# A change to a kernel

A Trainium2 kernel in raw Bass. Each change is traced through the code before it is run; then its result is given, and at the end why.

## The inputs

From the reference program:

~~~python
kernel_name = 'mk_conv_seq_d2_conv_nchw192_r2_618e9b'
~~~

The reference program's inputs, by name, type and shape:

~~~text
x: float32 [4, 96, 32, 32]
L0_conv_gamma: float32 [96]
L0_conv_beta: float32 [96]
L0_conv_W_in: float32 [96, 384]
L0_conv_conv_w: float32 [192, 4]
L0_conv_conv_b: float32 [192]
L0_conv_W_xproj: float32 [192, 38]
L0_conv_W_dt: float32 [6, 192]
L0_conv_b_dt: float32 [192]
L0_conv_A_log: float32 [192, 16]
L0_conv_D: float32 [192]
L0_conv_W_out: float32 [192, 96]
L1_conv_bn_gamma: float32 [96]
L1_conv_bn_beta: float32 [96]
L1_conv_qkv_w: float32 [288, 96]
L1_conv_qkv_b: float32 [288]
L1_conv_dm_w: float32 [49, 32, 7, 7]
L1_conv_dm_b: float32 [49]
L1_conv_rel_bias: float32 [49, 6]
L1_conv_proj_w: float32 [96, 96]
L1_conv_proj_b: float32 [96]
L1_conv_c1_w: float32 [384, 96]
L1_conv_c1_b: float32 [384]
L1_conv_c2_w: float32 [96, 384]
L1_conv_c2_b: float32 [96]
~~~

## The kernel

This version passes the check below. Parts that the changes do not touch are left out, as marked.

~~~python
from contextlib import ExitStack
import concourse.bass as bass
from concourse import mybir
import numpy as np
F32 = mybir.dt.float32
BF16 = mybir.dt.bfloat16
ALU = mybir.AluOpType
ACT = mybir.ActivationFunctionType
AX = mybir.AxisListType
B, C, H, W = 4, 96, 32, 32
L = H * W
HALF = L // 2
E_IN, N_ST, RANK, TAPS = 192, 16, 6, 4
# ... lines 14 to 18 left out
ROWS = 3 * 2 * N_ST + RANK
LOADS = [4, 7, 12, 8]
HEADS, HD, WIN = 6, 16, 7
# ... lines 22 to 28 stand in the diff
HH = HP // 2
# ... lines 30 to 42 stand in the diff
def cols(th, n=HALF):
    return slice(th * n, (th + 1) * n)
TILE_ORDER = [("L", 0, 0), ("L", 1, 0), ("H", 0, 0), ("L", 0, 1), ("L", 1, 1), ("H", 0, 1),
              ("L", 2, 0), ("H", 1, 0), ("L", 3, 0), ("L", 2, 1), ("H", 1, 1), ("L", 3, 1)]
# ... lines 47 to 73 left out
DONE_AT = {p[1:]: p[0] + STEPS.get(p[1], 1) for p in PLAN}
# ... lines 75 to 79 left out
def tile_rows(t, b):
    return slice(0, E_LO) if TILE_ORDER[t][0] == "L" else slice(E_HI * (b % 2), E_HI * (b % 2) + E_HI)
def seq_slot(b, d):
    return 2 * (b % 2) + d
def tile_seqs(t):
    kind, i, d = TILE_ORDER[t]
# ... lines 86 to 92 stand in the diff
        def ps(name, shape):
            return ctx.enter_context(nc.psum_tensor(name, shape, F32))
        def sem(name):
            return ctx.enter_context(nc.semaphore(name))
# ... lines 97 to 99 left out
        w_dt = sb("w_dt", [ROWS, E_IN])
        w_out = sb("w_out", [128, 2, C])
# ... lines 102 to 107 stand in the diff
        xn = sb("xn", [C, B, PAD + L + PAD])
        var = sb("var", [C, L])
        t3, t4 = sb("t3", [128, L]), sb("t4", [128, L])
        conv_w_rows = t3[0:C, 0:TAPS * E_IN].rearrange("p (j e) -> p j e", j=TAPS)
        w_in = t3[0:C, TAPS * E_IN:(TAPS + 1) * E_IN]
# ... lines 113 to 128 left out
        loaded = [sem(f"loaded{i}") for i in range(4)]
# ... lines 130 to 144 left out
        soft_act = sem("soft_act")
        soft = sem("soft")
# ... lines 147 to 152 left out
        bu_done = sem("bu_done")
# ... lines 154 to 159 left out
        def J(*job):
            return JOBS.index(job) + 1
        def bank(*job):
            return f_ps[:, J(*job) % 2, :]
        def left(eng, n):
            same = [j for j in JOBS[:n] if (j[0] == "out") == (JOBS[n - 1][0] == "out")]
            eng.wait_ge(left_dve if JOBS[n - 1][0] == "out" else left_act, len(same))
# ... lines 167 to 171 left out
        def _(sp):
# ... lines 173 to 191 left out
            for group, done in zip(groups, loaded):
                for dst, src in group:
                    sp.dma_start(dst, src).then_inc(done, 16)
            for k in range(UNITS):
                tile, n = divmod(k, N_ST)
                if n == 0:
                    for b, d in tile_seqs(tile):
                        sp.wait_ge(c_stored[seq_slot(b, d)], 16 * (b // 2 + 1))
                if k >= C_RING:
                    sp.wait_ge(hc_done, k - C_RING + 1)
                kind, i, d = TILE_ORDER[tile]
# ... lines 203 to 213 left out
        def _(pe):
# ... lines 215 to 227 left out
            def conv_job(tile, th, j):
                kind, i, d = TILE_ORDER[tile]
                s = (2 * PAD - j if d else j) + th * HALF
                out = bank("conv", tile, th)
                if j == 0:
                    free(J("conv", tile, th))
                    pe.wait_ge(normalised, (i if kind == "L" else 2 * i + 1) + 1)
# ... lines 235 to 243 left out
            def xp_job(b, d, th, part):
                out = bank("xp", b, d, th)[0:ROWS, :]
                low, high = tile_of("L", b, d), tile_of("H", b // 2, d)
                if part == 0:
                    free(J("xp", b, d, th))
                    pe.wait_ge(xr_ready, CONVS.index(low) + 1)
                    pe.matmul(out, w_x[:, 0, :], xr_of(low)[:, cols(th)], start=True, stop=False)
                else:
                    pe.wait_ge(xr_ready, CONVS.index(high) + 1)
# ... lines 253 to 296 left out
            def spread_b(k):
# ... lines 298 to 300 left out
                if n == 0:
                    for s in tile_seqs(tile):
                        pe.wait_ge(st_done, SEQS.index(s) + 1)
# ... lines 304 to 330 left out
            pe.wait_ge(loaded[0], 16 * LOADS[0])
            for name, b in FIRST[0:4]:
                if name == "cen" and b == 1:
                    pe.wait_ge(loaded[1], 16 * LOADS[1])
# ... lines 335 to 341 left out
            pe.wait_ge(loaded[2], 16 * LOADS[2])
# ... lines 343 to 352 left out
            pe.wait_ge(loaded[3], 16 * LOADS[3])
# ... lines 354 to 363 left out
        def _(act):
            def leave(job, out, src, func=ACT.Identity, **kw):
                act.wait_ge(job_done, J(*job))
                nc.scalar.activation(out, src, func, **kw).then_inc(left_act, 1)
            def xi(b, s):
                return xn[:, b, PAD + s.start:PAD + s.stop]
            def center_left(b, th):
# ... lines 371 to 376 left out
                nc.scalar.activation(var[:, cols(th)], xi(b, cols(th)), ACT.Square).then_inc(squared, 1)
# ... lines 378 to 382 left out
            def affine(b):
                act.wait_ge(scaled, b + 1)
                nc.scalar.activation(xi(b, cols(0, L)), xi(b, cols(0, L)), ACT.Identity, scale=norm[:, 0:1],
                                     bias=norm[:, 1:2]).then_inc(normalised, 1)
            def conv_left(tile, th):
# ... lines 388 to 397 left out
                leave(("conv", tile, th), xr_of(tile)[:, cols(th)], bank("conv", tile, th),
                      bias=conv_b[:, kind_of(tile):kind_of(tile) + 1])
# ... lines 400 to 402 left out
            def xp_left(b, d, th):
                slot = seq_slot(b, d)
                if b >= 2 and th == 0:
                    act.wait_ge(c_stored[slot], 16)
                    act.wait_ge(st_done, SEQS.index((b - 2, d)) + 1)
                    act.wait_ge(job_done, J("dt", tile_of("H", 0, d), 1))
                leave(("xp", b, d, th), dbc[:, slot, cols(th)], bank("xp", b, d, th)[0:ROWS, :], ACT.Copy)
                if th == 1:
                    left(act, J("xp", b, d, 1))
                    act.dma_start(c_d[2 * b + d], dbc[N_ST:2 * N_ST, slot, :]).then_inc(c_stored[slot], 16)
                    if b >= 2:
                        act.wait_ge(spread, N_ST * (tile_of("H", 0, d) + 1))
# ... lines 415 to 421 left out
                nc.scalar.activation(mid[0:32, :], dbc[0:32, slot, :], ACT.Copy).then_inc(st_mid, 1)
            def dt_left(tile, th):
# ... lines 424 to 430 stand in the diff
                nc.scalar.activation(dt[:, tile % 2, cols(th)], bank("dt", tile, th), ACT.Relu,
                                     bias=b_dt[:, kind:kind + 1])
                nc.scalar.activation(t3[:, cols(th)], bank("dt", tile, th), ACT.Abs, bias=b_dt[:, kind:kind + 1])\
                    .then_inc(left_act, 1)
# ... lines 435 to 442 stand in the diff
                leave(("z", g, th), z[:, cols(th)], bank("z", g, th))
                if th == 1:
                    left(act, J("z", g, 1))
                    nc.scalar.activation(z[:, :], z[:, :], ACT.Silu).then_inc(z_ready, 1)
            def front(k):
                for at, name, *job in PLAN:
                    done = DONE_AT[(name, *job)]
# ... lines 450 to 467 left out
                    if done == k and name == "z":
                        z_left(*job)
            def decay(k):
                if k >= UNITS:
# ... lines 472 to 478 stand in the diff
                                     scale=a_neg[:, kind_of(tile), n:n + 1]).then_inc(exp_done, 1)
            def copy_y(k):
                tile, n = divmod(k - SUM_LAG, N_ST)
                if n == 0 and 0 < tile <= N_TILES and TILE_ORDER[tile - 1][2] == 0:
                    g = 3 * ((tile - 1) // 6) + (tile - 1) % 3
                    act.wait_ge(summed, N_ST * tile)
                    if g >= 3:
                        for b, _ in tile_seqs(group_tiles(g - 3)[0]):
                            act.wait_ge(job_done, J("out", g - 3, b, 1))
                    nc.scalar.activation(y[:, g % 3, :], y_ps[:, :], ACT.Copy).then_inc(y_copied, 1)
            act.wait_ge(loaded[0], 16 * LOADS[0])
# ... lines 490 to 501 left out
            act.wait_ge(loaded[2], 16 * LOADS[2])
# ... lines 503 to 527 left out
        def scale_norm(engine, eng, b):
            eng.wait_ge(inverse, b + 1)
            engine.tensor_tensor(xn[:, b, PAD:PAD + L], xn[:, b, PAD:PAD + L], var[:, :], ALU.mult)\
                .then_inc(scaled, 1)
        def rest(engine, eng, i):
            b, d = SEQS[i]
            slot = seq_slot(b, d)
            eng.wait_ge(st_high, i + 1)
            eng.wait_ge(c_stored[slot], 16 * (b // 2 + 1))
            engine.tensor_tensor(dbc[0:96, slot, :], dbc[0:96, slot, :], st[:, slot, :], ALU.subtract)\
                .then_inc(st_rest, 1)
        def lowest(engine, eng, i):
            slot = seq_slot(*SEQS[i])
# ... lines 541 to 569 stand in the diff
                    done = DONE_AT[(name, *job)]
                    if name == "xp" and job[2] == 1:
                        if done + 1 == k:
                            rest(nc.gpsimd, pool, SEQS.index(tuple(job[0:2])))
# ... lines 574 to 581 stand in the diff
                            soft_more(nc.gpsimd, pool, job[0])
                        if done + 4 == k:
                            soft_sum(nc.gpsimd, pool, job[0])
                        if done + 5 == k:
# ... lines 586 to 601 left out
        def _(dve):
            def add_out(g, b, th):
                dve.wait_ge(job_done, J("out", g, b, th))
# ... lines 605 to 607 left out
            def gate(g):
                f, r = group_tiles(g)
                kind = kind_of(f)
                dve.wait_ge(summed, N_ST * (r + 1))
                dve.wait_ge(skip_sum, g + 1)
                nc.vector.scalar_tensor_tensor(out=y_ps[:, :], in0=xr_of(f), scalar=d_skip[:, kind:kind + 1],
                                               in1=y_ps[:, :], op0=ALU.mult, op1=ALU.add).then_inc(y_skip, 1)
                dve.wait_ge(y_skip, g + 1)
                dve.wait_ge(z_ready, g + 1)
                nc.vector.tensor_tensor(y[:, g % 3, :], y_ps[:, :], z[:, :], ALU.mult).then_inc(gated, 1)
# ... lines 618 to 624 stand in the diff
            def scan(k):
                d = TILE_ORDER[k // N_ST][2]
                dve.wait_ge(exp_done, k + 1)
                dve.wait_ge(bu_done, k + 1)
                if k >= H_RING:
                    dve.wait_ge(hc_done, k - H_RING + 1)
                nc.vector.tensor_tensor_scan(
                    scan_order(h[:, k % H_RING, :], d), scan_order(a[:, k % A_RING, :], d),
                    scan_order(bu[:, k % 2, :], d), 0.0, ALU.mult, ALU.add).then_inc(scanned, 1)
            def front(k):
                for at, name, *job in PLAN:
                    if name == "out" and at == k:
                        add_out(*job)
                tile, n = divmod(k - SUM_LAG + 1, N_ST)
                if n == 0 and 0 < tile <= N_TILES and TILE_ORDER[tile - 1][2] == 1:
                    gate(3 * ((tile - 1) // 6) + (tile - 1) % 3)
# ... lines 641 to 646 stand in the diff
                j = slice(2 * part, 2 * part + 2)
                nc.vector.tensor_tensor(w_taps[:, j, :], conv_w_rows[:, j, :],
# ... lines 649 to 652 left out
            dve.wait_ge(loaded[2], 16 * LOADS[2])
            nc.vector.tensor_copy(pick[:, :, :], pick_f.unsqueeze(2).broadcast_to([ROWS - RANK, N_ST, 128]))\
                .then_inc(set_up, 1)
# ... lines 656 to 662 stand in the diff
            dt_times_x(nc.vector, dve, 0)
            lowest(nc.vector, dve, 0)
            dve.wait_ge(loaded[3], 16 * LOADS[3])
            for k in range(UNITS):
# ... lines 667 to 677 stand in the diff
            return ctx.enter_context(nc.sbuf_tensor(name, shape, dt))
        def ps(name, shape):
            return ctx.enter_context(nc.psum_tensor(name, shape, F32))
        def sem(name):
            return ctx.enter_context(nc.semaphore(name))
        qkv_w = sb("qkv_w", [C, 3 * C])
        qkv_s = sb("qkv_s", [C, 3 * C])
        qkv_b = sb("qkv_b", [128, 3])
# ... lines 686 to 692 stand in the diff
        w_odd = sb("w_odd", [128, WIN, 64])
        w_both = sb("w_both", [128, WIN, 64])
        eye = sb("eye", [128, 128])
        rel = sb("rel", [128, HEADS // 2])
        dm_b = sb("dm_b", [128, 1])
        proj_w, proj_b = sb("proj_w", [C, C]), sb("proj_b", [C, 1])
# ... lines 699 to 713 stand in the diff
        up = sb("up", [128, 3, L])
        sc_ps = ps("sc_ps", [128, 2, HALF])
        e_ps = ps("e_ps", [128, 2 * HALF])
        acc_ps = ps("acc_ps", [128, 2 * HALF])
        g_ps = ps("g_ps", [128, G_BANKS, HALF])
        mx = e_ps[:, 2 * HALF - W:]
        acc_v = acc_ps.rearrange("p (k c x) -> p k c x", k=2, x=W)
        loaded = [sem(f"l1_loaded{i}") for i in range(3)]
        padded = sem("padded")
        zeroed = sem("zeroed")
        bn_step = sem("bn_step")
# ... lines 725 to 733 left out
        dif_in = [sem(f"dif_in{i}") for i in range(2)]
# ... lines 735 to 741 stand in the diff
        soft = sem("soft")
# ... lines 743 to 748 left out
        o_stored = sem("o_stored")
        o_in = sem("o_in")
        out_s = sem("out_stored")
# ... lines 752 to 760 left out
        def job_list():
            seq = [("bias", 0), ("qkv", 0, 0), ("qkv", 0, 1), ("bias", 1), ("qkv", 0, 2), ("qkv", 0, 3), ("bias", 2),
                   ("qkv", 0, 4), ("qkv", 0, 5)]
            seq += [("qkv", b, i) for b in range(1, B) for i in range(6)]
            seq += [("mlp", b, i) for b in range(B) for i in range(10)]
            return {name: n + 1 for n, name in enumerate(seq)}
# ... lines 767 to 772 stand in the diff
        def load_odd(eng, image):
            b, hd = divmod(image, HEADS)
            p, slot = image // 2, image % X4_RING
            eng.wait_ge(odd_stored[hd // 4], 16 * (b + 1))
            src = qk_d[image, 0, 0]
            eng.dma_start(x4[:, slot, 0, :, :].rearrange("p y x -> p (y x)"),
                          bass.AP(src.tensor, src.offset, [[HP, 4], [3 * HH * HP, 2 * HD], [1, H // 2 * HP]]))\
                .then_inc(odd_in[p % 2], 16)
        def load_dif(eng, image):
            b, hd = divmod(image, HEADS)
            p, slot = image // 2, image % X4_RING
            eng.wait_ge(dif_stored[hd // 4], 16 * (b + 1))
            for plane, taps in ((1, 4), (2, 3)):
                src = qk_d[image, 0, plane]
                eng.dma_start(x4[0:32 * taps, slot, plane, :, :].rearrange("p y x -> p (y x)"),
                              bass.AP(src.tensor, src.offset, [[HP, taps], [3 * HH * HP, 2 * HD], [1, H // 2 * HP]]))\
                    .then_inc(dif_in[p % 2], 16)
        @block.sync
        def _(sp):
# ... lines 792 to 802 left out
            def store_odd(b, m):
                heads = (4, 2)[m]
                left(sp, ("qkv", b, 2 * m + 1))
                sp.dma_start(qk_d[HEADS * b + 4 * m:HEADS * b + 4 * m + heads, :, 0].rearrange("i c n -> (i c) n"),
                             qk[0:32 * heads, m, 0, :, :].rearrange("p y x -> p (y x)"))\
                    .then_inc(odd_stored[m], 16)
            def store_dif(b, m):
                heads = (4, 2)[m]
                sp.wait_ge(differed, 2 * (2 * b + m) + 2)
                sp.dma_start(qk_d[HEADS * b + 4 * m:HEADS * b + 4 * m + heads, :, 1:].rearrange("i c s n -> (i c) s n"),
                             qk[0:32 * heads, m, 2:4, :, :].rearrange("p s y x -> p s (y x)"))\
# ... lines 814 to 822 stand in the diff
                    sp.wait_ge(pp, pp_before(j - 1))
# ... lines 824 to 849 stand in the diff
            with nc.allow_non_contiguous_dma(reason="small weights"):
                for dst, src in first:
                    sp.dma_start(dst, src).then_inc(loaded[0], 16)
                sp.wait_ge(padded, 1)
                for dst, src in second:
                    sp.dma_start(dst, src).then_inc(loaded[1], 16)
# ... lines 856 to 874 stand in the diff
                    store_dif(b, m)
                store_v(b)
                if b < 3:
                    load_tile(b - 1)
            for j in range(TILES):
                store_o(j)
                if j + 2 < TILES:
                    load_tile(j + 2)
# ... lines 883 to 893 stand in the diff
                if job > G_BANKS:
                    left(pe, list(JOB)[job - G_BANKS - 1])
            def bank(job):
                return g_ps[:, job % G_BANKS, :]
            def bias(m):
# ... lines 899 to 928 left out
            def mlp(b, i):
                n = JOB["mlp", b, i]
                free(n)
                if i < 2:
                    if i == 0:
                        pe.wait_ge(o_in, 16 * (b + 1))
                    pe.matmul(bank(n)[0:C, :], proj_w[:, :], o[:, cols(i)], start=True, stop=True)\
                        .then_inc(job_done, 1)
# ... lines 937 to 943 stand in the diff
                    left(pe, ("mlp", b, 4 + 3 * th))
                    for m in range(3):
                        mm = pe.matmul(bank(n)[0:C, :], c2_w[:, m, :], up[:, m, cols(th)], start=(m == 0),
                                       stop=(m == 2))
                    mm.then_inc(job_done, 1)
            pe.wait_ge(loaded[0], 16 * L1_LOADS[0])
            pe.wait_ge(bn_step, BN_DONE)
# ... lines 951 to 954 left out
            pe.wait_ge(loaded[1], 16 * L1_LOADS[1])
            pe.wait_ge(w_ready, 1)
            for p in range(PAIRS):
                score(p)
# ... lines 959 to 966 stand in the diff
        def _(act):
            def qkv(b, i):
# ... lines 969 to 972 left out
                src = g_ps[0:rows, n % G_BANKS, :]
                if m < 2:
# ... lines 975 to 977 left out
                    at0 = qk[0:rows, m, 0, 8 * th + 1, R:R + W]
                    dst = bass.AP(at0.tensor, at0.offset, [list(at0.ap[0]), [HH * HP + HP, 2], [HP, 8], [1, W]])
# ... lines 980 to 987 stand in the diff
            def store_scores(p):
                if p == 0:
                    act.wait_ge(rel_ready, 1)
                for q, plane in enumerate((2, 0, 1)):
                    act.wait_ge(scored, 3 * p + q + 1)
                    if p >= 2 and q == 0:
                        act.wait_ge(sc_stored[p % 2], 32 * (p // 2))
                    if q == 0:
                        nc.scalar.activation(sc[:, p % 2, plane, :], sc_ps[:, (3 * p + q) % 2, :], ACT.Identity,
                                             bias=rel[:, p % 3:p % 3 + 1]).then_inc(sc_out, 1)
# ... lines 998 to 1007 stand in the diff
                for i in range(2):
                    load_dif(act, 2 * p + i)
            def exps(j):
                act.wait_ge(less, j + 1)
                nc.scalar.activation(at[:, j % 2], at[:, j % 2], ACT.Exp).then_inc(exped, 1)
                act.wait_ge(exped, j + 1)
                if j:
                    act.wait_ge(pv, row_start(j - 1, DVE_ROWS[j - 1] - 1) + 1)
                nc.scalar.activation(e_rows(0, DVE_ROWS[j]), at[:, j % 2, 0:WIN * DVE_ROWS[j], :], ACT.Copy)\
                    .then_inc(e_copied, 1)
            def mlp(b):
                for i in range(2, 8):
                    n = JOB["mlp", b, i]
                    m, th = (i - 2) % 3, (i - 2) // 3
                    act.wait_ge(job_done, n)
                    nc.scalar.activation(up[:, m, cols(th)], g_ps[:, n % G_BANKS, :], ACT.Gelu,
                                         bias=c1_b[:, m:m + 1]).then_inc(left_act, 1)
            act.wait_ge(bn_step, BN_VAR)
            nc.scalar.activation(bn_scale[:, :], bn_mv[:, 1:2], ACT.Sqrt, bias=bn[:, 2:3]).then_inc(bn_step, 1)
            act.wait_ge(zeroed, 1)
            for m in range(3):
                act.wait_ge(left_dve, m + 1)
                if m == 2:
# ... lines 1031 to 1041 stand in the diff
                    load_x4(p + 2)
# ... lines 1043 to 1057 stand in the diff
        def _(pool):
            def fold(base, first):
                for n, (lo, hi) in enumerate((((0, 3), (4, 7)), ((0, 2), (2, 4)))):
                    pool.wait_ge(pp, base + n)
                    nc.gpsimd.tensor_tensor(prod_p[:, lo[0]:lo[1]], prod_p[:, lo[0]:lo[1]], prod_p[:, hi[0]:hi[1]],
                                            ALU.add).then_inc(pp, 1)
                pool.wait_ge(pp, base + 2)
                if first:
                    nc.gpsimd.tensor_tensor(acc_p[:, :, :], prod_p[:, 0], prod_p[:, 1], ALU.add).then_inc(pp, 1)
                    return
                nc.gpsimd.tensor_tensor(prod_p[:, 0], prod_p[:, 0], prod_p[:, 1], ALU.add).then_inc(pp, 1)
                pool.wait_ge(pp, base + 3)
# ... lines 1070 to 1080 stand in the diff
                        pool.wait_ge(normed, j)
                    if base:
                        pool.wait_ge(pp, base)
                    product(nc.gpsimd, j, dy, 0, WIN, at[:, j % 2, WIN * dy:WIN * dy + WIN, :],
                            prod_p[:, :, :, :]).then_inc(pp, 1)
                    fold(base + 1, n == 0)
        @block.vector
        def _(dve):
            nc.vector.memset(w_even[:, :, :], 0.0)
            nc.vector.memset(w_odd[:, :, :], 0.0)
# ... lines 1091 to 1099 stand in the diff
            dve.wait_ge(loaded[0], 16 * L1_LOADS[0])
            dve.wait_ge(bn_step, BN_VAR + 2)
            nc.vector.tensor_tensor(bn_scale[:, :], bn_scale[:, :], bn[:, 0:1], ALU.mult).then_inc(bn_step, 1)
            dve.wait_ge(bn_step, BN_VAR + 3)
            nc.vector.tensor_tensor(bn_shift[:, :], bn_mv[:, 0:1], bn_scale[:, :], ALU.mult).then_inc(bn_step, 1)
            dve.wait_ge(bn_step, BN_VAR + 4)
            nc.vector.tensor_tensor(bn_shift[:, :], bn[:, 1:2], bn_shift[:, :], ALU.subtract).then_inc(bn_step, 1)
            nc.vector.tensor_scalar(qkv_s[:, :], qkv_w[:, :], bn_scale[:, 0:1], None, ALU.mult).then_inc(bn_step, 1)
            def bias(m):
                rows, n = (128, 64, C)[m], JOB["bias", m]
                dve.wait_ge(job_done, n)
                nc.vector.scalar_tensor_tensor(out=qkv_bias[0:rows, m:m + 1], in0=g_ps[0:rows, n % G_BANKS, 0:1],
                                               scalar=qkv_b[0:rows, m:m + 1], in1=qkv_scale[0:rows, m:m + 1],
                                               op0=ALU.add, op1=ALU.mult).then_inc(left_dve, 1)
            def differences(b, m):
                rows = (128, 64)[m]
                odd, even = qk[0:rows, m, 0], qk[0:rows, m, 1]
                left(dve, ("qkv", b, 2 * m + 1))
                if b:
                    dve.wait_ge(dif_stored[m], 16 * b)
                nc.vector.tensor_tensor(qk[0:rows, m, 2], even, odd, ALU.subtract).then_inc(differed, 1)
                nc.vector.tensor_tensor(qk[0:rows, m, 3, 0:HH - 1], even[:, 1:], odd[:, 0:HH - 1], ALU.subtract)\
                    .then_inc(differed, 1)
            def mlp_out(b, i):
                n = JOB["mlp", b, i]
                bias = proj_b if i < 2 else c2_b
# ... lines 1126 to 1136 stand in the diff
                    .then_inc(soft, 1)
                dve.wait_ge(soft, 3 * j + 1)
                nc.vector.tensor_tensor(at[:, j % 2], at[:, j % 2], mx.unsqueeze(1).broadcast_to([128, K2, W]),
                                        ALU.subtract).then_inc(less, 1)
            def row(j, dy):
# ... lines 1142 to 1145 left out
                if dy == 0:
                    product(nc.vector, j, dy, 0, 2, e, acc_v).then_inc(pv, 1)
                    product(nc.vector, j, dy, 2, WIN, e, prod_v[:, 2:]).then_inc(pv, 1)
                    n = 2
                else:
                    product(nc.vector, j, dy, 0, WIN, e, prod_v[:, :, :, :]).then_inc(pv, 1)
                    n = 1
                for k in range(2 * n - 2, WIN - 1, 2):
                    dve.wait_ge(pv, base + n)
                    nc.vector.tensor_tensor(acc_v, acc_v, prod_v[:, k:k + 2], ALU.add).then_inc(pv, 1)
                    n += 1
                dve.wait_ge(pv, base + n)
                nc.vector.tensor_tensor(acc_v[:, 0], acc_v[:, 0], prod_v[:, WIN - 1], ALU.add).then_inc(pv, 1)
            def tile(j):
                dve.wait_ge(exped, j + 1)
                nc.vector.tensor_reduce(den[:, 0, :], at[:, j % 2].rearrange("p k x -> p x k"), AX.X, ALU.add)\
# ... lines 1162 to 1168 stand in the diff
                        maximum(j + 1)
                    for m, i in DVE_MLP.get((j, dy), ()):
# ... lines 1171 to 1176 stand in the diff
                nc.vector.tensor_tensor(acc_p[:, :, :], acc_p[:, :, :], acc_v[:, 1], ALU.add).then_inc(pv, 1)
                dve.wait_ge(pv, base + 1)
                nc.vector.tensor_tensor(acc_v[:, 0], acc_v[:, 0], acc_p[:, :, :], ALU.add).then_inc(pv, 1)
# ... lines 1180 to 1186 stand in the diff
            bias(0)
            dve.wait_ge(zeroed, 1)
            differences(0, 0)
            bias(1)
            bias(2)
            dve.wait_ge(loaded[1], 16 * L1_LOADS[1])
# ... lines 1193 to 1216 stand in the diff
    q_scale[:, 0:2] = np.tile(np.repeat([HD ** -0.5, 1.0], HD), 4)[:, None]
    return {"center": center, "ident": np.eye(128), "pick": np.tile(np.eye(2 * N_ST, N_ST), (3, 1)),
# ... lines 1219 to 1251 left out
~~~

## The check

Each version is built for the chip and then run in the instruction-level simulator with its race detector on. The run must end, and the outputs must be finite and agree with the reference within bounds. A version can fail by a data race, a semaphore race, a deadlock, NaN or inf, wrong values, a read of memory that it has not written, or a refusal by the build. The simulator fills memory that was never written with NaN and refuses most reads of bytes that still belong to an earlier tile. The race detector takes semaphore waits and drains, with what follows from them, as order. Queue order serves between TensorE's matmuls and transposes, except in the row-tile case below; on another engine it does not order a compute instruction's write after an earlier compute instruction's read, whatever the distance. It also counts as data races, when nothing orders them, two engines on one PSUM bank and 32-partition quadrant, reads included; two matmuls from different row tiles of one tiling mode into one bank and quadrant; and two Pool instructions in which different Q7 cores both read or both write the same 16 partitions, the cores being counted from each operand's start partition. A wait on an engine's compute instruction covers its earlier compute instructions. Most reads of SBUF or PSUM bytes last written under another tensor's name are refused, padding included.

## Change 1, to the kernel above

~~~diff
--- before.py
+++ after.py
@@ -22,7 +22,6 @@
 K2 = WIN * WIN
 R = WIN // 2
 HP = H + 2 * R
-V_ROW = HD * HP
 IMAGES = B * HEADS
 PAIRS = IMAGES // 2
 TILES = IMAGES // 4
@@ -30,13 +29,16 @@
 X4_RING = 4
 G_BANKS = 2
 BN_EPS = 1e-5
-BN_VAR, BN_DONE = 2 * B + 1, 2 * B + 7
+BN_VAR, BN_DONE = 3, 9
 L1_LOADS = [7, 7, 6]
 DVE_ROWS = (4, 4, 4, 4, 4, 4)
-DVE_MLP = {(4, 0): ((0, 0),), (4, 1): ((0, 8),), (4, 2): ((1, 0),), (4, 3): ((1, 8),), (5, 2): ((2, 0),),
-           (5, 3): ((2, 8),)}
-EXP_AFTER = (1, 3, 6, 8, 10)
+DVE_MLP = {(3, 0): ((0, 0),), (4, 0): ((0, 8),), (4, 1): ((1, 0),), (4, 3): ((1, 8),), (5, 2): ((2, 0),),
+           (5, WIN): ((2, 8),)}
+MLP0_AFTER = {8: (0, 1), 9: range(2, 8), 10: (8, 9)}
+GELU0_AFTER = 9
+EXP_AFTER = ((1, 2), (3, 2), (6, 0), (8, 1), (10, 2))
 LOAD_O = (1, 3, 4, 5)
+DIFFERENCES = ((0, 0), (1, 0))
 LAST_TILE = [(HEADS * b + HEADS - 1) // 4 for b in range(B)]
 def scan_order(ap, direction):
     return ap if direction == 0 else ap[:, ::-1]
@@ -86,7 +88,7 @@
     return [(i, d)] if kind == "L" else [(2 * i, d), (2 * i + 1, d)]
 def tile_of(kind, i, d):
     return TILE_ORDER.index((kind, i, d))
-def mamba(nc, t, x1, c_d):
+def mamba(nc, t, x1, bn_stats, c_d):
     with ExitStack() as ctx:
         def sb(name, shape, dt=F32):
             return ctx.enter_context(nc.sbuf_tensor(name, shape, dt))
@@ -102,6 +104,7 @@
         a_neg = sb("a_neg", [128, 2, N_ST])
         conv_b, b_dt, d_skip = (sb(n, [128, 2]) for n in ("conv_b", "b_dt", "d_skip"))
         norm = sb("norm", [C, 3])
+        minus_one = sb("minus_one", [128, 1])
         center = sb("center", [C, 2, C])
         ident = sb("ident", [128, 128])
         pick = sb("pick", [ROWS - RANK, N_ST, 128], BF16)
@@ -424,7 +427,7 @@
                 kind = kind_of(tile)
                 if th == 0:
                     if tile:
-                        act.wait_ge(soft, 5 * tile)
+                        act.wait_ge(soft, 4 * tile)
                     if tile >= 2:
                         act.wait_ge(exp_done, N_ST * (tile - 1))
                 act.wait_ge(job_done, J("dt", tile, th))
@@ -435,8 +438,14 @@
             def softplus(tile):
                 left(act, J("dt", tile, 1))
                 nc.scalar.activation(t3[:, :], t3[:, :], ACT.Exp, scale=-1.0).then_inc(soft_act, 1)
-                act.wait_ge(soft_act, 2 * tile + 1)
+                act.wait_ge(soft_act, 4 * tile + 1)
                 nc.scalar.activation(t4[:, :], t3[:, :], ACT.Ln, bias=1.0).then_inc(soft_act, 1)
+                if tile >= 2:
+                    act.wait_ge(bu_done, N_ST * (tile - 1))
+                nc.scalar.activation(u[:, tile % 2, :], t3[:, :], ACT.Identity, bias=1.0).then_inc(soft_act, 1)
+                act.wait_ge(soft_act, 4 * tile + 3)
+                nc.scalar.activation(u[:, tile % 2, :], u[:, tile % 2, :], ACT.Identity, bias=minus_one[:, 0:1])\
+                    .then_inc(soft_act, 1)
             def z_left(g, th):
                 if g and th == 0:
                     act.wait_ge(gated, g)
@@ -472,7 +481,7 @@
                     return
                 tile, n = divmod(k, N_ST)
                 if n == 0:
-                    act.wait_ge(soft, 5 * tile + 4)
+                    act.wait_ge(soft, 4 * tile + 3)
                 if k >= A_RING:
                     act.wait_ge(scanned, k - A_RING + 1)
                 nc.scalar.activation(a[:, k % A_RING, :], dt[:, tile % 2, :], ACT.Exp,
@@ -541,29 +550,24 @@
             eng.wait_ge(st_mid, 2 * i + 2)
             engine.tensor_tensor(st[0:32, slot, :], dbc[0:32, slot, :], mid[0:32, :], ALU.subtract)\
                 .then_inc(st_done, 1)
-        def soft_one(engine, eng, tile):
-            eng.wait_ge(soft_act, 2 * tile + 2)
-            if tile >= 2:
-                eng.wait_ge(bu_done, N_ST * (tile - 1))
-            engine.tensor_scalar(u[:, tile % 2, :], t3[:, :], 1.0, 1.0, ALU.add, ALU.subtract).then_inc(soft, 1)
         def soft_lost(engine, eng, tile):
-            eng.wait_ge(soft, 5 * tile + 1)
+            eng.wait_ge(soft_act, 4 * tile + 4)
             engine.tensor_tensor(t4[:, :], t4[:, :], u[:, tile % 2, :], ALU.subtract).then_inc(soft, 1)
         def soft_more(engine, eng, tile):
-            eng.wait_ge(soft, 5 * tile + 2)
+            eng.wait_ge(soft, 4 * tile + 1)
             engine.tensor_tensor(t4[:, :], t4[:, :], t3[:, :], ALU.add).then_inc(soft, 1)
         def soft_sum(engine, eng, tile):
-            eng.wait_ge(soft, 5 * tile + 3)
+            eng.wait_ge(soft, 4 * tile + 2)
             engine.tensor_tensor(dt[:, tile % 2, :], dt[:, tile % 2, :], t4[:, :], ALU.add).then_inc(soft, 1)
         def dt_times_x(engine, eng, tile):
-            eng.wait_ge(soft, 5 * tile + 4)
+            eng.wait_ge(soft, 4 * tile + 3)
             eng.wait_ge(xr_ready, CONVS.index(tile) + 1)
             engine.tensor_tensor(u[:, tile % 2, :], dt[:, tile % 2, :], xr_of(tile), ALU.mult).then_inc(soft, 1)
         @block.gpsimd
         def _(pool):
             def skip(g):
                 f, r = group_tiles(g)
-                pool.wait_ge(soft, 5 * (r + 1))
+                pool.wait_ge(soft, 4 * (r + 1))
                 nc.gpsimd.tensor_tensor(xr_of(f), xr_of(f), xr_of(r), ALU.add).then_inc(skip_sum, 1)
             def front(k):
                 for at, name, *job in PLAN:
@@ -574,8 +578,6 @@
                         if done + 2 == k:
                             lowest(nc.gpsimd, pool, SEQS.index(tuple(job[0:2])))
                     if name == "dt" and job[1] == 1:
-                        if done + 1 == k:
-                            soft_one(nc.gpsimd, pool, job[0])
                         if done + 2 == k:
                             soft_lost(nc.gpsimd, pool, job[0])
                         if done + 3 == k:
@@ -618,7 +620,7 @@
             def times_b(k):
                 tile, n = divmod(k, N_ST)
                 if n == 0:
-                    dve.wait_ge(soft, 5 * (tile + 1))
+                    dve.wait_ge(soft, 4 * (tile + 1))
                 dve.wait_ge(spread, k + 1)
                 nc.vector.tensor_tensor(bu[:, k % 2, :], bu[:, k % 2, :], u[:, tile % 2, :], ALU.mult)\
                     .then_inc(bu_done, 1)
@@ -641,6 +643,7 @@
             for b in range(B):
                 nc.vector.memset(xn[:, b, 0:PAD], 0.0)
                 nc.vector.memset(xn[:, b, PAD + L:], 0.0)
+            nc.vector.memset(minus_one[:, :], -1.0)
             nc.vector.memset(norm[:, 2:3], LN_EPS).then_inc(set_up, 1)
             dve.wait_ge(loaded[1], 16 * LOADS[1])
             for part in range(2):
@@ -656,7 +659,6 @@
             dve.wait_ge(a_exp, 1)
             nc.vector.tensor_scalar(a_neg[:, :, :], a_neg[:, :, :], -1.0, None, ALU.mult).then_inc(set_up, 1)
             rest(nc.vector, dve, 0)
-            soft_one(nc.vector, dve, 0)
             soft_lost(nc.vector, dve, 0)
             soft_more(nc.vector, dve, 0)
             soft_sum(nc.vector, dve, 0)
@@ -667,11 +669,14 @@
                 times_b(k)
                 scan(k)
                 front(k)
+            for n in range(2 * B - 2):
+                left(dve, J("out", 4, n // 2, 1) if n // 2 == 2 else J("out", 4, 3, 1))
+                nc.vector.bn_stats(bn_stats[:, n, :], x1[:, n // 2, cols(n % 2)])
             gate(5)
             for _, *job in LAST:
                 add_out(*job)
             left(dve, len(JOBS))
-def attention(nc, t, x1, scratch):
+def attention(nc, t, x1, bn_stats, scratch):
     scores_d, v_d, o_d, qk_d = scratch
     with ExitStack() as ctx:
         def sb(name, shape, dt=F32):
@@ -686,7 +691,6 @@
         qkv_bias = sb("qkv_bias", [128, 3])
         qkv_scale = sb("qkv_scale", [128, 3])
         bn = sb("bn", [C, 3])
-        bn_stats = sb("bn_stats", [C, 2 * B, nc.vector.BN_STATS_DIM])
         bn_mv = sb("bn_mv", [C, nc.vector.BN_AGGR_DIM])
         bn_scale, bn_shift = sb("bn_scale", [C, 1]), sb("bn_shift", [C, 1])
         w_even = sb("w_even", [128, WIN, 64])
@@ -699,15 +703,14 @@
         c1_w, c1_b = sb("c1_w", [C, 4 * C]), sb("c1_b", [128, 3])
         c2_w, c2_b = sb("c2_w", [128, 3, C]), sb("c2_b", [C, 1])
         qk = sb("qk", [128, 2, 4, HH, HP])
-        v = sb("v", [C, 2, H, HP])
+        v = sb("v", [C, 2, HP, HP])
         x4 = sb("x4", [128, X4_RING, 3, H // 2, HP])
         sc = sb("sc", [128, 2, 3, HALF])
         at = sb("at", [128, 2, K2, W])
         den = sb("den", [128, 2, W])
-        vw = sb("vw", [128, 2, WIN, HD, HP])
+        vw = sb("vw", [128, 2, HD, WIN, HP])
         prod_v = sb("prod_v", [128, WIN, HD, W])
         prod_p = sb("prod_p", [128, WIN, HD, W])
-        zeros = prod_p[0:IMAGES].rearrange("p k c x -> p (k c x)")[:, 0:R * V_ROW]
         acc_p = sb("acc_p", [128, HD, W])
         o_t = sb("o_t", [128, HD, W])
         o = sb("o", [C, L])
@@ -735,7 +738,6 @@
         scored = sem("scored")
         sc_out = sem("sc_out")
         sc_stored = [sem(f"sc_stored{i}") for i in range(2)]
-        sides = sem("sides")
         v_stored = [sem(f"v_stored{b}") for b in range(B)]
         at_in = [sem(f"at_in{i}") for i in range(2)]
         vw_in = [sem(f"vw_in{i}") for i in range(2)]
@@ -767,6 +769,8 @@
         JOB = job_list()
         def by_dve(name):
             return name[0] == "bias" or name[0] == "mlp" and name[2] not in range(2, 8)
+        def parity(b, e):
+            return x1[:, b, :].rearrange("p (r e x) -> p r e x", e=2, x=W)[:, :, e, :]
         def left(eng, name):
             mine = [n for n in JOB if by_dve(n) == by_dve(name)]
             eng.wait_ge(left_dve if by_dve(name) else left_act, mine.index(name) + 1)
@@ -814,9 +818,8 @@
                     .then_inc(dif_stored[m], 16)
             def store_v(b):
                 left(sp, ("qkv", b, 5))
-                for hd in range(HEADS):
-                    sp.dma_start(v_d[HEADS * b + hd, R:R + H].rearrange("y c x -> c y x"),
-                                 v[HD * hd:HD * hd + HD, b % 2, :, :]).then_inc(v_stored[b], 16)
+                sp.dma_start(v_d[HEADS * b:HEADS * (b + 1)].rearrange("i c n -> (i c) n"),
+                             v[:, b % 2].rearrange("p y x -> p (y x)")).then_inc(v_stored[b], 16)
             def load_tile(j):
                 if j >= 2:
                     sp.wait_ge(pv, pv_before(j - 1))
@@ -824,26 +827,25 @@
                 for i in range(2):
                     sp.wait_ge(sc_stored[i], 32 * (j + 1))
                 for i in range(4):
-                    src = scores_d[4 * j + i]
+                    sp.dma_start(at[32 * i:32 * i + 32, j % 2, :, :],
+                                 scores_d[4 * j + i].rearrange("k (y x) -> y k x", x=W)).then_inc(at_in[j % 2], 16)
+                for b in range(4 * j // HEADS, (4 * j + 3) // HEADS + 1):
+                    sp.wait_ge(v_stored[b], 16)
+                for i in range(4):
                     for e in range(2):
-                        sp.dma_start(at[32 * i + 16 * e:32 * i + 16 * e + 16, j % 2, :, :],
-                                     src[:, e].rearrange("k (r x) -> r k x", x=W)).then_inc(at_in[j % 2], 16)
-                sp.wait_ge(sides, 32)
-                for b in range(4 * j // HEADS, (4 * j + 3) // HEADS + 1):
-                    sp.wait_ge(v_stored[b], 16 * HEADS)
-                for i in range(4):
-                    src = v_d[4 * j + i]
-                    win = bass.AP(src.tensor, src.offset, [[V_ROW, 2], [2 * V_ROW, H // 2], [1, WIN * V_ROW]])
-                    sp.dma_start(vw[32 * i:32 * i + 32, j % 2].rearrange("p r c x -> p (r c x)"), win)\
-                        .then_inc(vw_in[j % 2], 16)
+                        src = v_d[4 * j + i, 0]
+                        win = bass.AP(src.tensor, src.offset + e * HP,
+                                      [[2 * HP, H // 2], [HP * HP, HD], [1, WIN * HP]])
+                        at0 = 32 * i + 16 * e
+                        sp.dma_start(vw[at0:at0 + 16, j % 2].rearrange("p c r x -> p c (r x)"), win)\
+                            .then_inc(vw_in[j % 2], 16)
             def store_o(j):
                 sp.wait_ge(normed, j + 1)
                 for i in range(4):
-                    for e in range(2):
-                        sp.dma_start(o_d[4 * j + i].rearrange("c (r e x) -> e r c x", e=2, x=W)[e],
-                                     o_t[32 * i + 16 * e:32 * i + 16 * e + 16, :, :]).then_inc(o_stored, 16)
+                    sp.dma_start(o_d[4 * j + i].rearrange("c (y x) -> y c x", x=W), o_t[32 * i:32 * i + 32, :, :])\
+                        .then_inc(o_stored, 16)
             def load_o(b):
-                sp.wait_ge(o_stored, 128 * (LAST_TILE[b] + 1))
+                sp.wait_ge(o_stored, 64 * (LAST_TILE[b] + 1))
                 if b:
                     sp.wait_ge(job_done, JOB["mlp", b - 1, 1])
                 sp.dma_start(o[:, :], o_d[HEADS * b:HEADS * (b + 1)].rearrange("i c n -> (i c) n")).then_inc(o_in, 16)
@@ -856,19 +858,20 @@
             sp.wait_ge(zeroed, 1)
             store_odd(0, 0)
             load_odd(sp, 0)
+            load_odd(sp, 1)
             store_dif(0, 0)
-            load_odd(sp, 2)
             load_dif(sp, 0)
-            load_dif(sp, 2)
+            load_dif(sp, 1)
+            for image in (2, 3):
+                load_odd(sp, image)
+            for image in (2, 3):
+                load_dif(sp, image)
+            store_odd(0, 1)
+            store_dif(0, 1)
+            store_v(0)
             with nc.allow_non_contiguous_dma(reason="small weights"):
                 for dst, src in third:
                     sp.dma_start(dst, src).then_inc(loaded[2], 16)
-            store_odd(0, 1)
-            store_dif(0, 1)
-            sp.wait_ge(zeroed, 3)
-            for side in (0, R + H):
-                sp.dma_start(v_d[:, side:side + R].rearrange("i r c x -> i (r c x)"), zeros).then_inc(sides, 16)
-            store_v(0)
             for b in range(1, B):
                 for m in range(2):
                     store_odd(b, m)
@@ -883,11 +886,10 @@
                 if j in LOAD_O:
                     load_o(LOAD_O.index(j))
             for b in range(B):
-                for th in range(2):
-                    left(sp, ("mlp", b, 8 + th))
-                    sp.dma_start(t["out"][b][:, cols(th)], x1[:, b, cols(th)]).then_inc(out_s, 16)
-            sp.wait_ge(out_s, 32 * B)
-            sp.wait_ge(o_stored, 32 * IMAGES)
+                left(sp, ("mlp", b, 9))
+                sp.dma_start(t["out"][b], x1[:, b, :]).then_inc(out_s, 16)
+            sp.wait_ge(out_s, 16 * B)
+            sp.wait_ge(o_stored, 16 * IMAGES)
         @block.tensor
         def _(pe):
             def free(job):
@@ -937,7 +939,7 @@
                 elif i < 8:
                     m, th = (i - 2) % 3, (i - 2) // 3
                     left(pe, ("mlp", b, th))
-                    pe.matmul(bank(n)[:, :], c1_w[:, 128 * m:128 * m + 128], x1[:, b, cols(th)], start=True,
+                    pe.matmul(bank(n)[:, :], c1_w[:, 128 * m:128 * m + 128], parity(b, th), start=True,
                               stop=True).then_inc(job_done, 1)
                 else:
                     th = i - 8
@@ -959,8 +961,11 @@
                 if p + 1 < B:
                     for i in range(6):
                         qkv(p + 1, i)
-            pe.wait_ge(loaded[2], 16 * L1_LOADS[2])
-            for b in range(B):
+                if p == 7:
+                    pe.wait_ge(loaded[2], 16 * L1_LOADS[2])
+                for i in MLP0_AFTER.get(p, ()):
+                    mlp(0, i)
+            for b in range(1, B):
                 for i in range(10):
                     mlp(b, i)
         @block.scalar
@@ -980,8 +985,8 @@
                     src = src.rearrange("p (t u x) -> p u t x", u=2, x=W)
                 else:
                     if b >= 2 and th == 0:
-                        act.wait_ge(v_stored[b - 2], 16 * HEADS)
-                    dst = v[:, b % 2, 16 * th:16 * th + 16, R:R + W]
+                        act.wait_ge(v_stored[b - 2], 16)
+                    dst = v[:, b % 2, R + 16 * th:R + 16 * th + 16, R:R + W]
                     src = src.rearrange("p (y x) -> p y x", x=W)
                 nc.scalar.activation(dst, src, ACT.Identity, bias=qkv_bias[0:rows, m:m + 1],
                                      scale=qkv_scale[0:rows, m:m + 1]).then_inc(left_act, 1)
@@ -998,10 +1003,14 @@
                     else:
                         nc.scalar.activation(sc[:, p % 2, plane, :], sc_ps[:, (3 * p + q) % 2, :], ACT.Copy)\
                             .then_inc(sc_out, 1)
+                    if q < 2 and (p, q) in EXP_AFTER:
+                        exps(EXP_AFTER.index((p, q)))
                 act.wait_ge(sc_out, 3 * p + 3)
                 for i in range(2):
-                    act.dma_start(scores_d[2 * p + i], sc[64 * i:64 * i + K2, p % 2, 0:2, :])\
-                        .then_inc(sc_stored[p % 2], 16)
+                    act.dma_start(scores_d[2 * p + i].rearrange("k (e n) -> k e n", e=2),
+                                  sc[64 * i:64 * i + K2, p % 2, 0:2, :]).then_inc(sc_stored[p % 2], 16)
+                if (p, 2) in EXP_AFTER:
+                    exps(EXP_AFTER.index((p, 2)))
             def load_x4(p):
                 for i in range(2):
                     load_odd(act, 2 * p + i)
@@ -1031,11 +1040,6 @@
                     act.wait_ge(zeroed, 2)
                 for i in range(2):
                     qkv(0, 2 * m + i)
-                if m == 0:
-                    load_odd(act, 1)
-                    load_odd(act, 3)
-                    load_dif(act, 1)
-                    load_dif(act, 3)
             for p in range(PAIRS):
                 store_scores(p)
                 if p + 2 < PAIRS:
@@ -1043,15 +1047,15 @@
                 if p + 1 < B:
                     for i in range(6):
                         qkv(p + 1, i)
-                if p in EXP_AFTER:
-                    exps(EXP_AFTER.index(p))
-            for b in range(B):
+                if p == GELU0_AFTER:
+                    mlp(0)
+            for b in range(1, B):
                 if b == 2:
                     exps(TILES - 1)
                 mlp(b)
         def product(engine, j, dy, lo, hi, e, prod):
-            win = vw[:, j % 2, dy]
-            shifted = bass.AP(win.tensor, win.offset + lo, [list(win.ap[0]), [1, hi - lo], [HP, HD], [1, W]])
+            win = vw[:, j % 2, :, dy, :]
+            shifted = bass.AP(win.tensor, win.offset + lo, [list(win.ap[0]), [1, hi - lo], [WIN * HP, HD], [1, W]])
             return engine.tensor_tensor(prod, shifted, e[:, lo:hi].unsqueeze(2).broadcast_to([128, hi - lo, HD, W]),
                                         ALU.mult)
         @block.gpsimd
@@ -1070,11 +1074,9 @@
                 nc.gpsimd.tensor_tensor(acc_p[:, :, :], acc_p[:, :, :], prod_p[:, 0], ALU.add).then_inc(pp, 1)
             nc.gpsimd.memset(qk[:, :, :, :, :], 0.0).then_inc(zeroed, 1)
             nc.gpsimd.memset(v[:, :, :, :], 0.0).then_inc(zeroed, 1)
-            nc.gpsimd.memset(zeros, 0.0).then_inc(zeroed, 1)
-            pool.wait_ge(sides, 32)
             for j in range(TILES):
                 pool.wait_ge(exped, j + 1)
-                pool.wait_ge(vw_in[j % 2], 64 * (j // 2 + 1))
+                pool.wait_ge(vw_in[j % 2], 128 * (j // 2 + 1))
                 for n, dy in enumerate(range(DVE_ROWS[j], WIN)):
                     base = pp_before(j) + max(5 * n - 1, 0)
                     if n == 0 and j:
@@ -1091,9 +1093,9 @@
             nc.vector.memset(rel[:, :], 0.0)
             nc.vector.memset(dm_b[:, :], 0.0)
             nc.vector.memset(bn[:, 2:3], BN_EPS).then_inc(padded, 1)
-            for n in range(2 * B):
+            for n in range(2 * B - 2, 2 * B):
                 nc.vector.bn_stats(bn_stats[:, n, :], x1[:, n // 2, cols(n % 2)]).then_inc(bn_step, 1)
-            dve.wait_ge(bn_step, 2 * B)
+            dve.wait_ge(bn_step, 2)
             nc.vector.bn_aggr(bn_mv[:, :], bn_stats[:, :, :]).then_inc(bn_step, 1)
             dve.wait_ge(bn_step, BN_VAR + 1)
             nc.vector.reciprocal(bn_scale[:, :], bn_scale[:, :]).then_inc(bn_step, 1)
@@ -1126,11 +1128,12 @@
                 dve.wait_ge(job_done, n)
                 if i >= 8:
                     left(dve, ("mlp", b, i - 8))
-                nc.vector.scalar_tensor_tensor(out=x1[:, b, cols(i % 2)], in0=g_ps[0:C, n % G_BANKS, :],
-                                               scalar=bias[:, 0:1], in1=x1[:, b, cols(i % 2)],
+                nc.vector.scalar_tensor_tensor(out=parity(b, i % 2),
+                                               in0=g_ps[0:C, n % G_BANKS, :].rearrange("p (r x) -> p r x", x=W),
+                                               scalar=bias[:, 0:1], in1=parity(b, i % 2),
                                                op0=ALU.add, op1=ALU.add).then_inc(left_dve, 1)
             def maximum(j):
-                dve.wait_ge(at_in[j % 2], 128 * (j // 2 + 1))
+                dve.wait_ge(at_in[j % 2], 64 * (j // 2 + 1))
                 if j:
                     dve.wait_ge(less, j)
                 nc.vector.tensor_reduce(mx, at[:, j % 2].rearrange("p k x -> p x k"), AX.X, ALU.max)\
@@ -1162,7 +1165,7 @@
                     .then_inc(soft, 1)
                 dve.wait_ge(soft, 3 * j + 2)
                 nc.vector.reciprocal(den[:, 1, :], den[:, 0, :]).then_inc(soft, 1)
-                dve.wait_ge(vw_in[j % 2], 64 * (j // 2 + 1))
+                dve.wait_ge(vw_in[j % 2], 128 * (j // 2 + 1))
                 dve.wait_ge(e_copied, j + 1)
                 for dy in range(DVE_ROWS[j]):
                     if dy == DVE_ROWS[j] - 1 and j + 1 < TILES:
@@ -1171,6 +1174,12 @@
                         mlp_out(m, i)
                         mlp_out(m, i + 1)
                     row(j, dy)
+                    if (j, dy) in DIFFERENCES:
+                        for m in range(2):
+                            differences(2 + DIFFERENCES.index((j, dy)), m)
+                for m, i in DVE_MLP.get((j, WIN), ()):
+                    mlp_out(m, i)
+                    mlp_out(m, i + 1)
                 base = row_start(j, DVE_ROWS[j])
                 dve.wait_ge(pv, base)
                 dve.wait_ge(pp, pp_before(j + 1))
@@ -1180,7 +1189,7 @@
                 dve.wait_ge(pv, base + 2)
                 dve.wait_ge(soft, 3 * j + 3)
                 if j:
-                    dve.wait_ge(o_stored, 128 * j)
+                    dve.wait_ge(o_stored, 64 * j)
                 nc.vector.tensor_tensor(o_t[:, :, :], acc_v[:, 0],
                                         den[:, 1, :].unsqueeze(1).broadcast_to([128, HD, W]),
                                         ALU.mult).then_inc(normed, 1)
@@ -1193,24 +1202,22 @@
             nc.vector.tensor_tensor(w_both[:, :, :], w_even[:, :, :], w_odd[:, :, :], ALU.add).then_inc(w_ready, 1)
             nc.vector.tensor_scalar(rel[:, :], rel[:, :], dm_b[:, 0:1], None, ALU.add).then_inc(rel_ready, 1)
             differences(0, 1)
-            for b in range(1, B - 1):
-                for m in range(2):
-                    differences(b, m)
+            for m in range(2):
+                differences(1, m)
             maximum(0)
-            for m in range(2):
-                differences(B - 1, m)
             for j in range(TILES):
                 tile(j)
             for i in (0, 1, 8, 9):
                 mlp_out(B - 1, i)
 def program(nc, t):
-    scratch = (nc.dram_tensor("scores_d", (IMAGES, K2, 2, HALF), F32, kind="Internal").ap(),
-               nc.dram_tensor("v_d", (IMAGES, HP, HD, HP), F32, kind="Internal").ap(),
+    scratch = (nc.dram_tensor("scores_d", (IMAGES, K2, L), F32, kind="Internal").ap(),
+               nc.dram_tensor("v_d", (IMAGES, HD, HP * HP), F32, kind="Internal").ap(),
                nc.dram_tensor("o_d", (IMAGES, HD, L), F32, kind="Internal").ap(),
                nc.dram_tensor("qk_d", (IMAGES, 2 * HD, 3, HH * HP), F32, kind="Internal").ap())
-    with nc.sbuf_tensor("x1", [C, B, L], F32) as x1:
-        mamba(nc, t, x1, nc.dram_tensor("c_d", (2 * B, N_ST, L), F32, kind="Internal").ap())
-        attention(nc, t, x1, scratch)
+    with nc.sbuf_tensor("x1", [C, B, L], F32) as x1, \
+            nc.sbuf_tensor("bn_stats", [C, 2 * B, nc.vector.BN_STATS_DIM], F32) as bn_stats:
+        mamba(nc, t, x1, bn_stats, nc.dram_tensor("c_d", (2 * B, N_ST, L), F32, kind="Internal").ap())
+        attention(nc, t, x1, bn_stats, scratch)
 def constants():
     center = np.stack([np.eye(C) - 1.0 / C, np.full((C, C), 1.0 / C)], 1)
     q_scale = np.ones((128, 3))
~~~

### Trace

**Step 1. The hunks, in order.**
- Constants: `V_ROW` goes, `BN_VAR, BN_DONE = 3, 9`, new `DVE_MLP`, `MLP0_AFTER`, `GELU0_AFTER`, `EXP_AFTER`, `DIFFERENCES`.
- `mamba`: takes `bn_stats`; adds `minus_one`; `soft` counts 4 per tile, `soft_act` counts 4; `soft_one` moves to two ScalarE instructions writing `u`.
- DVE: `minus_one` memset; six `bn_stats` after the unit loop.
- `attention`: `v` padded to `[C,2,HP,HP]`, `vw` becomes `[128,2,HD,WIN,HP]`, `zeros` and `sides` go.
- DMAs: `store_v`, `load_tile`, `store_o`, score stores, output stores, with new counts on `v_stored`, `at_in`, `vw_in`, `o_stored`.
- Order: early image loads all on SP; batch 0's MLP inside the pair loop; exps inside `store_scores`; differences 2 and 3 inside tiles 0 and 1.
- `parity(b, e)` views of `x1` in the MLP.

**Step 2. `soft_act` and `u`.** Tile t: Exp gives 4t+1; Ln waits for that and gives 4t+2; the first Identity gives 4t+3; the second waits `4 * tile + 3` and gives 4t+4. `soft_lost` waits 4t+4. For t=0 these are 1, 2, 3, 4; for t=11, 45 to 48. The first Identity reads `t3` after the wait on 4t+1. Is the old `u[tile % 2]` still read? `act.wait_ge(bu_done, N_ST * (tile - 1))` covers all `times_b` of tile t-2: for t=2, 16. The next tile's Abs overwrites `t3` only after `act.wait_ge(soft, 4 * tile)`, which follows `soft_lost`, hence both Identity reads, and `soft_more`. The reuse is ordered.

**Step 3. `soft`.** lost gives 4t+1, more 4t+2, sum 4t+3, times_x 4t+4. `decay` waits 4t+3 for `dt`; `times_b` and `skip` wait 4(t+1). These agree.

**Step 4. `minus_one`.** The memset precedes the `norm` memset, whose `set_up` increment covers it. ScalarE reaches softplus only after conv results made from DVE's later `w_taps` and handed on by job waits, so the write precedes the read. A `[128,1]` bias is legal.

**Step 5. Can the moved `bu_done` wait stall ScalarE?** It asks for units of tile t-2, whose decays were already demanded by `exp_done` at `N_ST * (tile - 1)` in `dt_left`. Those units need `spread`, earlier exps and `hc_done`. The exact `PLAN` is left out; the printed lines show no dependence on a later ScalarE instruction.

**Step 6. `bn_stats`.** n=0..3 wait `J("out", 4, 3, 1)`, n=4,5 wait `J("out", 4, 2, 1)`. Group 4 is H1, batches 2 and 3; group 5 is L3. Batches 0, 1 and 2 are finished once group 4 is. If `("out", 4, 3, 1)` stood in `LAST`, DVE would wait on its own later add; `PLAN` and `LAST` are left out. `gate(4)` falls at the end of tile 10, with a whole tile left in the loop, so an in-loop placement is natural. The six instructions lack an increment, but the later adds and `left(dve, len(JOBS))` cover them before `bn_aggr`. Then 2 stats, aggr 3, Sqrt 4, reciprocal 5, mult 6, mult 7, subtract and `qkv_s` 8 and 9: this matches 3 and 9. The tensor is one name across both halves, so no foreign-name read arises.

**Step 7. Space.** `v` grows by 2·6·38·4 = 1824 bytes; the visible attention tensors come to about 200,000 bytes against roughly 212,992 usable. Mamba grows by about 200 bytes.

**Step 8. `v` through DRAM.** Pool zeroes all of `v` (`zeroed` 2), ScalarE waits for 2 and writes rows 3..34. `store_v` waits for `left(qkv,b,5)`, so the border is ordered too. It writes 96 rows of 1444: the whole of six images. `v_stored` reaches 16, as all waiters ask. No waiter for `zeroed` 3 or `sides` survives. `prod_p` is written by `product` before `fold` reads it.

**Step 9. `vw`.** For e=1, r=15: start 38 + 15·76 = 1178, plus 266 = 1444, the image's exact end. Eight DMAs give 128; both users wait 128·(j//2+1). `product` now steps `WIN * HP` = 266 per channel, matching the layout.

**Step 10. Scores and output order.** A score row is two planes of 512; read as `(y x)`, partition 16e+r gets plane e, row r, as before. Four DMAs give 64. `o_t` is stored in that order, so `cols(i)` of `o` is parity i, and `parity(b, i)` picks rows 2r+i of `x1`. c1, gelu and c2 stay in that order and return through the same view; the output DMA takes natural `x1`. `o_stored`: 64 per tile, 384 = 16·24 in total.

**Step 11. Early cycle check.** SP loads images 0 to 3, then stores batch 0's second half and `v`. For b=1, `differences(1, m)` precede `maximum(0)`. `load_tile(0)` then feeds `maximum(0)`, and exps(0) follows pair 1. For b=2, SP waits for tile 0's row 0, which needs only exps(0) and qkv(2), issued after pair 1. `load_tile(1)` needs pairs 2 and 3, stored before exps(1). For b=3 the differences come in tile 1 row 0, before that tile needs `store_o(0)` at its end and `maximum(2)` in row 3. No cycle closes.

**Step 12. Middle and end.** PE after pair 8 waits `o_in` 16, from `store_o(1)`, which needs exps(1) only. exps(3) at (8,1) needs `maximum(3)`, hence pairs 6 and 7. mlp(0,2) after score(9) waits `mlp_out(0,0)` in tile 3 row 0, which has exps(3). ScalarE reaches `mlp(0)` after `store_scores(9)`, whose matmuls preceded it. exps(4) needs score(10), issued before mlp(0,8). Tile 4 row 0 drains mlp(0,8) and (0,9), freeing banks for mlp(1,0). At (5,2) mlp(2,0) has `load_o(2)` after tile 4; (5,WIN) follows exps(5) and gelu 2. DVE evacuates in `JOB` order, so `left_dve` counts hold.

**Step 13. `x1` overlap.** PE may read parity 0 while DVE writes parity 1. The rows interleave but share no byte. c1's moving operand is 16×32 = 512 columns, one bank; DVE's PSUM input is the only one of its two tensors in PSUM, as the Trainium skill demands.

**Step 14. Forecast.** No fault follows from printed lines. The riskiest new access is the `x1` read by the early `bn_stats`, closed by `left(dve, J("out", 4, ...))`, with the unseen place of that job in the schedule as the residual danger. The version is expected to pass.

Verdict before the run: it passes the check (chance of passing: 77 in 100).

### Result

The version passed the check.

## Why change 1 passed

A near version deadlocked:

~~~text
DeadlockException: Deadlock detected!
simulate(): machine quiescent with 23 timeline(s) still parked — deadlock:
  Core 0: DVE waits for ACT, ACT waits for DVE.
  Core 0: DVE is stuck at I-7087 (EventSemaphore, just before kernel.py:1119): left_act (Sem148) is 12 and must be >= 14. ACT I-6569 (Activation, kernel.py:990) would add 1, but comes 11 instructions after I-6550, where ACT is stuck; 35 more instructions would add to it.
  Core 0: ACT is stuck at I-6550 (Activation, kernel.py:1018): less (Sem172) is 0 and must be >= 1. DVE I-7097 (TensorTensor, kernel.py:1139) would add 1, but comes 7 instructions after I-7087, where DVE is stuck; 5 more instructions would add to it.
[cut]
~~~

From that version to this one:

~~~diff
--- before.py
+++ after.py
@@ -39,4 +39,5 @@
 EXP_AFTER = ((1, 2), (3, 2), (6, 0), (8, 1), (10, 2))
 LOAD_O = (1, 3, 4, 5)
+DIFFERENCES = ((0, 0), (1, 0))
 LAST_TILE = [(HEADS * b + HEADS - 1) // 4 for b in range(B)]
 def scan_order(ap, direction):
@@ -1003,5 +1004,5 @@
                         nc.scalar.activation(sc[:, p % 2, plane, :], sc_ps[:, (3 * p + q) % 2, :], ACT.Copy)\
                             .then_inc(sc_out, 1)
-                    if (p, q) in EXP_AFTER:
+                    if q < 2 and (p, q) in EXP_AFTER:
                         exps(EXP_AFTER.index((p, q)))
                 act.wait_ge(sc_out, 3 * p + 3)
@@ -1009,4 +1010,6 @@
                     act.dma_start(scores_d[2 * p + i].rearrange("k (e n) -> k e n", e=2),
                                   sc[64 * i:64 * i + K2, p % 2, 0:2, :]).then_inc(sc_stored[p % 2], 16)
+                if (p, 2) in EXP_AFTER:
+                    exps(EXP_AFTER.index((p, 2)))
             def load_x4(p):
                 for i in range(2):
@@ -1172,4 +1175,7 @@
                         mlp_out(m, i + 1)
                     row(j, dy)
+                    if (j, dy) in DIFFERENCES:
+                        for m in range(2):
+                            differences(2 + DIFFERENCES.index((j, dy)), m)
                 for m, i in DVE_MLP.get((j, WIN), ()):
                     mlp_out(m, i)
@@ -1197,10 +1203,7 @@
             nc.vector.tensor_scalar(rel[:, :], rel[:, :], dm_b[:, 0:1], None, ALU.add).then_inc(rel_ready, 1)
             differences(0, 1)
-            for b in range(1, B - 1):
-                for m in range(2):
-                    differences(b, m)
+            for m in range(2):
+                differences(1, m)
             maximum(0)
-            for m in range(2):
-                differences(B - 1, m)
             for j in range(TILES):
                 tile(j)
~~~

The tight place is the ScalarE/VectorE order around `exps(0)`, which now sits inside `store_scores(1)`, ahead of ScalarE's `qkv(2, i)`. `exps(0)` waits `less` 1, which follows `maximum(0)`.

In the near version VectorE ran `differences(2, 0)` before `maximum(0)`. Its `left(dve, ("qkv", b, 2 * m + 1))` asks 6·2+2 = 14, while batches 0 and 1 give 12. The message shows both ends: `left_act` 12 of 14 on DVE, `less` 0 of 1 on ACT.

Here only the differences of batches 0 and 1 precede `maximum(0)`. Batch 2 moves behind tile 0's `row(j, dy)` through `if (j, dy) in DIFFERENCES:`, and batch 3 into tile 1. The kernel before the change was safe because ScalarE ran `exps` after the `qkv(p + 1, i)` loop.

A second cycle was latent, not run alone. The near version called `exps(0)` before pair 1's score DMAs, yet `maximum(0)` needs `load_tile(0)`, which waits `sc_stored[1]` at 32. `if (p, 2) in EXP_AFTER:` now stands after those DMAs.

The rule comes from the code and the message: an engine parked on a wait never reaches its later increments.

On a chip. No chip run of this version is shown, and a pass in the simulator leaves that open.

The trace in hindsight. The forecast was right. Step 11 decided it: batch 2's differences come after the `exps(0)` that they blocked in the near version, and pairs 2 and 3 are "stored before exps(1)".

Step 12, "which needs exps(1) only", is false. SP runs `load_tile(2)` and `load_tile(3)` before `load_o(0)`; `load_tile(3)` waits `sc_stored` 32·4 = 128, pairs 6 and 7, and reaching pair 7 takes ScalarE past `exps(2)`. All precede pair 8, so no cycle.

Step 6, "a whole tile left in the loop", is false. `gate(4)` runs at k = 175 + `SUM_LAG`, leaving 16 − `SUM_LAG` trips; `gate(5)` called after the loop shows `SUM_LAG` is at least 1, so at most 15.

Steps 5 and 6 rested on the left-out `PLAN` and `LAST`; the pass settles both doubts for the simulator.

To carry over. When a wait moves earlier on one engine, list what that engine issues after it, and check that no instruction the awaited engine must pass first needs one of those, DMA stores included.
